# Flamingo block: cross-attention, top-k token graph mixing, and two expert layers

A Trainium2 kernel in raw Bass, and a series of changes to it. Each change is traced through the code, then its result is given.

The kernel handles 1024 tokens as eight tiles of 128 rows, in two halves of `HT` = 4 tiles, and each engine runs its own instruction stream. The tensor engine fills PSUM banks, ACT copies and activates, VectorE does the row statistics, the top-k `find` rounds and the gating, and the pool engine does `rsqrt`, the fp16 low halves and the indirect DMAs. After attention, routing and graph mixing, a loop over 32 expert pairs runs on all four engines, with work of the second half placed in chosen turns. Weights and activations are split into an fp16 high part written by ACT and a low part written by the pool or VectorE. Counting semaphores such as `hi_ready`, `rstd_ready` and `x3t_copied` order the hand-overs, a wait naming the count at which the work it depends on has finished.

## The inputs

The reference program's inputs, by name, type and shape:

~~~text
x: float32 [4, 256, 256]
ctx_512: float32 [4, 256, 64]
g_xattn: float32 [2]
g_ffn: float32 [2]
L0_xattn_W_k: float32 [64, 64]
L0_xattn_b_k: float32 [64]
L0_xattn_ln_gamma: float32 [256]
L0_xattn_ln_beta: float32 [256]
L0_ffn_weight: float32 [256, 256]
L0_ffn_scale: float32 [256]
L0_ffn_expert_masks: float32 [32, 256, 256]
L0_ffn_router_w: float32 [32, 256]
L1_xattn_Wq: float32 [64, 64]
L1_xattn_Wk: float32 [64, 64]
L1_xattn_gamma_raw: float32 []
L1_ffn_gate_w: float32 [64, 256]
L1_ffn_gu_w: float32 [64, 128, 256]
L1_ffn_dp_w: float32 [64, 256, 64]
L1_ffn_sh_gate_w: float32 [64, 256]
L1_ffn_sh_up_w: float32 [64, 256]
L1_ffn_sh_down_w: float32 [256, 64]
L1_ffn_sh_gate1_w: float32 [1, 256]
~~~

## The kernel

This version passes the check below. Parts that the changes do not touch are left out, as marked.

~~~python
from contextlib import ExitStack
import concourse.bass as bass
from concourse import mybir
ALU = mybir.AluOpType
ACT = mybir.ActivationFunctionType
F32 = mybir.dt.float32
F16 = mybir.dt.float16
U32 = mybir.dt.uint32
I32 = mybir.dt.int32
AX_X = mybir.AxisListType.X
P = 128
B, S, D = 4, 256, 256
DC = 64
T = B * S // P
HT = T // 2
HN = HT * P
C = D // P
E0 = 32
CAP = 32
SPARE = (HN - 1) // CAP
ROWS = 12
PIECES = ROWS // 2
MB, ME = 8, 4
E1, I1 = 64, 64
PAIRS = E1 // 2
NS = PAIRS + 1
WS = 4
TOPK = int(S * 0.3)
NEG = -3.0e38
EPS = 1e-5
EPS_SIM = 1e-6
SIM_SCALE = D ** -0.5
# ... lines 33 to 40 left out
    def need(self, step):
        self.engine.wait_ge(self.sem, step)
def flamingo_block(nc, x, ctx_t, g_xattn, g_ffn, wk_t, b_k, ln_gamma, ln_beta, w0_t, scale0, masks_t,
                   router_t, wq1_t, wk1_t, gamma_raw, gate_t, gu_t, dp_t, shg_t, shu_t, shd_t, shgate_t, out):
    with ExitStack() as stack:
        def sb(name, shape, dt=F32):
            return stack.enter_context(nc.sbuf_tensor(name, shape, dt))
        def sem(name):
            return stack.enter_context(nc.semaphore(name))
        X = sb("X", [P, T, D])
        XN = sb("XN", [P, T, D])
        Z = sb("Z", [P, T, D])
        SIM = sb("SIM", [P, T, S])
# ... lines 54 to 121 left out
        NR = 9
# ... lines 123 to 147 left out
        bank = [stack.enter_context(nc.psum_tensor(f"bank{j}", [P, 512], F32)) for j in range(8)]
# ... lines 149 to 179 left out
        pool_step, dve_step, act_step = sem("pool_step"), sem("dve_step"), sem("act_step")
        gates_done = sem("gates_done")
        var_ready, rstd_ready = sem("var_ready"), sem("rstd_ready")
        mask_ready = sem("mask_ready")
        proj_ready, proj_copied = sem("proj_ready"), sem("proj_copied")
        kvc_ready, gram_ready, gram_copied = sem("kvc_ready"), sem("gram_ready"), sem("gram_copied")
        xt0_ready, xt0_copied, sim_ready = sem("xt0_ready"), sem("xt0_copied"), sem("sim_ready")
        mean_ready, router_set, x1_ready = sem("mean_ready"), sem("router_set"), sem("x1_ready")
        nmr_ready, zr_ready = sem("nmr_ready"), sem("zr_ready")
        learned_ready = sem("learned_ready")
        learned_added = sem("learned_added")
        mix_ready, mixed = sem("mix_ready"), sem("mixed")
        sim_used, z_ready, exp_ready = sem("sim_used"), sem("z_ready"), sem("exp_ready")
        sim1_ready, sim1_copied = sem("sim1_ready"), sem("sim1_copied")
        xn_ready, xnt_ready, xnt_copied = sem("xn_ready"), sem("xnt_ready"), sem("xnt_copied")
        logits_ready, max_ready, exp0_ready = sem("logits_ready"), sem("max_ready"), sem("exp0_ready")
        oh_ready, rank_ready, spare_ready = sem("oh_ready"), sem("rank_ready"), sem("spare_ready")
        prior_ready, started_ready, owner_ready = sem("prior_ready"), sem("started_ready"), sem("owner_ready")
        owner_set, slot_ready, rank_read = sem("owner_set"), sem("slot_ready"), sem("rank_read")
        row_out = sem("row_out")
# ... lines 200 to 230 left out
        w_d = nc.dram_tensor("token_weights", (2, E1 + 1, HN), F32).ap()
        rows_d = nc.dram_tensor("routed_rows", (ROWS * P, 2 * D), F16).ap()
        y_d = [nc.dram_tensor(f"expert_rows{h}", (ROWS * P, D), F32).ap() for h in range(2)]
# ... lines 234 to 237 left out
        def _(sp):
            def load_row(dst, src, signal):
                sp.dma_start(dst, src.rearrange("(a d) -> a d", a=1).to_broadcast([P, src.shape[0]])
                             ).then_inc(signal, 16)
# ... lines 242 to 247 left out
            def load_spares(h):
                sp.wait_ge(owner_set, h + 1)
                owner = [sp.value_load(spare_e[0:1, h, j:j + 1], min_val=0, max_val=E0 - 1) for j in range(SPARE)]
                sp.wait_ge(mask_ready, MB)
                for j, e in enumerate(owner):
                    sp.dma_start(wov[h][j], m16[:, bass.ds(e, 1), :, :].rearrange("p e c o -> p (e c) o")
# ... lines 254 to 323 left out
        def _(pool):
# ... lines 325 to 334 left out
            nc.gpsimd.affine_select(out=ident16[:, :], in_=ident16[:, :], compare_op=ALU.not_equal, fill=1.0, base=0,
                                    pattern=[[-1, P]], channel_multiplier=1).then_inc(const_set, 1)
            pool.wait_ge(ones16_set, 1)
            nc.gpsimd.affine_select(out=before16[:, :], in_=ones16[:, :], compare_op=ALU.is_gt, fill=0.0, base=0,
                                    pattern=[[1, P]], channel_multiplier=-1).then_inc(const_set, 1)
# ... lines 340 to 345 left out
            count(shift_e[:, :], E0 - 1, -1)
            nc.gpsimd.memset(zero, 0.0).then_inc(zero_set, 1)
            nc.gpsimd.memset(mean_w[:, :], 1.0 / D).then_inc(const_set, 1)
            pool.wait_ge(x_in[1], 16)
            for m in range(MB):
                for c in range(C):
                    nc.gpsimd.dma_start(m16[:, ME * m:ME * (m + 1), c, :], mask_d[:, m, c, :, :]).then_inc(mask_in[m], 16)
            pool.wait_ge(const_set, 1)
            def rsqrt(r, n):
                pool.wait_ge(var_ready, r + 1)
                nc.gpsimd.tensor_tensor(rstd[:, r, 0:n], var_in[:, r, 0:n], minus_half[:, 0:n],
                                        ALU.pow).then_inc(rstd_ready, 1)
            def low_half(q):
                s = q % 2
                pool.wait_ge(hi_ready, q + 1)
                nc.gpsimd.tensor_tensor(gu16[:, q, 1, :, :], stage_gu[s], gu16[:, q, 0, :, :], ALU.subtract)
                nc.gpsimd.tensor_tensor(dp16[:, q, 1, :], stage_dn[s], dp16[:, q, 0, :],
                                        ALU.subtract).then_inc(lo_ready, 1)
            def scatter(h):
                pool.wait_ge(slot_ready, h + 1)
                pool.wait_ge(rows_ready, HT * (h + 1))
                if h == 0:
                    pool.wait_ge(zero_out, 16)
                else:
                    for j in range(3):
                        pool.wait_ge(xs_in[0][j], 16)
                for k in range(HT):
                    nc.gpsimd.indirect_dma_start(
                        out=rows_d, out_offset=bass.IndirectOffsetOnAxis(ap=slot[:, h, k:k + 1], axis=0),
                        in_=rows16[:, HT * h + k, :, :].rearrange("p s n -> p (s n)"), in_offset=None
                    ).then_inc(row_out, 16)
            def gather(h):
                pool.wait_ge(y_out, 16 * PIECES * (h + 1))
                for k in range(HT):
                    nc.gpsimd.indirect_dma_start(
                        out=Z[:, HT * h + k, :], out_offset=None, in_=y_d[h],
                        in_offset=bass.IndirectOffsetOnAxis(ap=slot[:, h, k:k + 1], axis=0)
                    ).then_inc(y_in[HT * h + k], 16)
            rsqrt(0, HT)
            pool.wait_ge(shared_hi, 2)
            nc.gpsimd.tensor_tensor(shared16[:, 1, :, :], shared_stage, shared16[:, 0, :, :],
                                    ALU.subtract).then_inc(shared_set, 1)
            nc.gpsimd.tensor_tensor(shared_dn16[:, 1, :], shared_dn_stage, shared_dn16[:, 0, :],
                                    ALU.subtract).then_inc(shared_set, 1)
            pool.wait_ge(gates_done, 1)
            steps(nc.gpsimd.tensor_scalar(k_mix[:, 2:3], tg[:, 4:5], -0.5, 0.5, ALU.mult, ALU.add))
            m = steps(nc.gpsimd.tensor_scalar(k_mix[:, 3:4], tg[:, 4:5], 0.125, 0.125, ALU.mult, ALU.add))
# ... lines 393 to 396 left out
            def low_rows(t):
                pool.wait_ge(hi16_ready, t + 1)
                nc.gpsimd.tensor_tensor(rows16[:, t, 1, :], XN[:, t, :], rows16[:, t, 0, :],
                                        ALU.subtract).then_inc(rows_ready, 1)
            def add_rows(t):
                pool.wait_ge(zw_ready, t + 1)
                m = steps(nc.gpsimd.tensor_tensor(Z[:, t, :], Z[:, t, :], scale_sb[:, :], ALU.mult))
                steps.need(m)
                nc.gpsimd.tensor_tensor(X[:, t, :], X[:, t, :], Z[:, t, :], ALU.add).then_inc(rows_added, 1)
            def add_learned(t):
                pool.wait_ge(learned_ready, t - HT + 1)
                nc.gpsimd.tensor_tensor(Z[:, t, :], Z[:, t, :], XN[:, t, :], ALU.add).then_inc(learned_added, 1)
            def low_step(n, s, m=P):
                pool.wait_ge(inter_ready, n + 1)
                pool.wait_ge(ihi_ready, n + 1)
                nc.gpsimd.tensor_tensor(inter16[0:m, s, 1, :], inter[0:m, s, :], inter16[0:m, s, 0, :], ALU.subtract
                                        ).then_inc(ilo_ready, 1)
            rsqrt(1, HT)
            low_half(0)
            rsqrt(2, HT)
            low_half(1)
            for t in range(HT):
                low_rows(t)
            scatter(0)
            rsqrt(3, HT)
            low_half(2)
            low_half(3)
            for t in range(HT, T):
                low_rows(t)
            scatter(1)
            gather(0)
            low_half(4)
            pool.wait_ge(late_in, 16 * 4)
            for t in range(HT):
                add_rows(t)
            low_half(5)
            rsqrt(4, HT)
            rsqrt(5, 2)
            rsqrt(6, 2)
            gather(1)
            low_step(0, 1, I1)
            low_step(1, 0)
            for n in range(2, NS):
                low_step(n, (n + 1) % 2)
                if n == 12:
                    rsqrt(7, HT)
                if 4 <= n < 12 and n % 2 == 0:
                    add_rows(HT + (n - 4) // 2)
                if n < PAIRS - 4:
                    low_half(n + 4)
                if 20 <= n < 20 + HT:
                    add_learned(n - 20 + HT)
                if n == 24:
                    rsqrt(8, HT)
        @block.scalar
        def _(act):
            def copy(dst, src, scale=1.0):
                return nc.scalar.activation(dst, src, ACT.Copy, scale=scale)
            act.dma_start(ctx_sb[0:DC, :], ctx_t).then_inc(ctx_in, 16)
            act.dma_start(wqk_sb[:, 0:DC], wq1_t).then_inc(qk_in, 16)
            act.dma_start(wqk_sb[:, DC:], wk1_t).then_inc(qk_in, 16)
            for h in range(2):
                act.wait_ge(proj_ready, h + 1)
# ... lines 460 to 463 left out
            def x_rows(b):
                act.wait_ge(xt0_ready, b + 1)
                if b >= 2:
                    act.wait_ge(sim_ready, b - 1)
                copy(x_t[:, b % 2, :, :].rearrange("p c n -> p (c n)"), ps_tr[b % 2][:, :]).then_inc(xt0_copied, 1)
            def gram_rows(b):
                act.wait_ge(gram_ready, b + 1)
                copy(gram[:, b, :, :].rearrange("p c n -> p (c n)"), ps_gram[b % 2][:, :]).then_inc(gram_copied, 1)
            def scale_rows(h):
                act.wait_ge(rstd_ready, 2 * h + 1)
                for t in range(HT * h, HT * h + HT):
                    act.wait_ge(sim_used, t + 1)
                    copy(Z[:, t, :], Z[:, t, :], rstd[:, 2 * h, t % HT:t % HT + 1]).then_inc(zr_ready, 1)
            def norm_rows(h, *tiles):
                act.wait_ge(nmr_ready, h + 1)
                act.wait_ge(sim_ready, 2 * h + 2)
                for t in tiles:
                    for dst in (rows16[:, t, 0, :], XN[:, t, :]):
                        last = nc.scalar.activation(dst, X[:, t, :], ACT.Identity, bias=nmr[:, t:t + 1],
                                                    scale=rstd[:, 2 * h + 1, t % HT:t % HT + 1])
                    last.then_inc(hi16_ready, 1)
            def mix_rows(h, *tiles):
                act.wait_ge(mix_ready, h + 1)
                for t in tiles:
                    k = t % HT
                    nc.scalar.activation(Z[:, t, :], X[:, t, :], ACT.Identity, bias=mix[:, 2, k:k + 1],
                                         scale=mix[:, 1, k:k + 1]).then_inc(mixed, 1)
            def learned_rows(*tiles):
                for t in tiles:
                    act.wait_ge(adj_ready, t + 1)
                    copy(XN[:, t, :], SIM[:, t, :], k_mix[:, 1:2]).then_inc(learned_ready, 1)
            def softmax_rows(h):
                for t in range(HT * h, HT * h + HT):
                    act.wait_ge(z_ready, h + 1)
                    nc.scalar.activation(Z[:, t, :], Z[:, t, :], ACT.Exp, bias=nmax[:, t:t + 1],
                                         accum_out=den[:, t:t + 1]).then_inc(exp_ready, 1)
            def qk_rows(h):
                for j, dst in enumerate((q_t, k_t)):
                    act.wait_ge(proj_ready, 3 + h)
                    copy(dst, ps_kv[h][j * DC:(j + 1) * DC, :]).then_inc(proj_copied, 1)
            def sim1_rows(h, *ks):
                for k in ks:
# ... lines 506 to 509 left out
            def high_half(q):
# ... lines 511 to 516 left out
                copy(gu16[:, q, 0, :, :], stage_gu[s])
                copy(dp16[:, q, 0, :], stage_dn[s]).then_inc(hi_ready, 1)
            x_rows(0)
            qk_rows(0)
# ... lines 521 to 534 left out
            act.wait_ge(small_in, 16 * 3)
            copy(shared16[:, 0, :, :], shared_stage).then_inc(shared_hi, 1)
            copy(shared_dn16[:, 0, :], shared_dn_stage).then_inc(shared_hi, 1)
            qk_rows(1)
            def router_rows(h):
                for u in (2 * h, 2 * h + 1):
                    act.wait_ge(xnt_ready, u + 1)
                    if u >= 2:
                        act.wait_ge(logits_ready, h)
                    copy(xn_t[:, u % 2, :, :].rearrange("p c n -> p (c n)"), ps_xr[u][:, :]).then_inc(xnt_copied, 1)
            def router_exp(h):
                act.wait_ge(max_ready, h + 1)
# ... lines 547 to 568 left out
            def tanh_rows(h):
                act.wait_ge(rows_ready, HT * (h + 1))
                rows = XN[:, HT * h:HT * h + HT, :].rearrange("p t n -> p (t n)")
                nc.scalar.activation(rows, SIM[:, HT * h:HT * h + HT, :].rearrange("p t n -> p (t n)"), ACT.Tanh,
                                     scale=0.5).then_inc(act_step, 1)
                act.wait_ge(act_step, h + 2)
                nc.scalar.activation(rows, rows, ACT.Copy, bias=1.0).then_inc(th_ready, 1)
# ... lines 576 to 609 left out
            def weigh_rows(*tiles):
                for t in tiles:
                    act.wait_ge(y_in[t], 16)
                    copy(Z[:, t, :], Z[:, t, :], wtop[:, t:t + 1]).then_inc(zw_ready, 1)
# ... lines 614 to 638 left out
            def prep_rows(h):
                if h == 0:
                    act.wait_ge(x3t_ready, 1)
                    copy(xn_t[:, 0, :, :].rearrange("p c n -> p (c n)"), ps_x3t[0][0][:, :]).then_inc(x3t_copied, 1)
                    copy(x16[:, 0, 0, :, 0:256], ps_x3t[0][0][:, :].rearrange("p (c n) -> p c n", c=C)
                         ).then_inc(x16hi_ready, 1)
                    act.wait_ge(x3t_copied, 2)
                    copy(x16[:, 0, 0, :, 256:512], xn_t[:, 1, :, :]).then_inc(x16hi_ready, 1)
                    return
                for u in (2 * h, 2 * h + 1):
                    act.wait_ge(x3t_ready, u + 1)
                    act.wait_ge(x16_ready, u - 1)
                    act.wait_ge(logits1_ready, h)
                    copy(xn_t[:, u % 2, :, :].rearrange("p c n -> p (c n)"), ps_x3t[h][u % 2][:, :]).then_inc(x3t_copied, 1)
                    act.wait_ge(x3t_copied, u + 1)
                    copy(x16[:, h, 0, :, (u % 2) * 256:(u % 2 + 1) * 256], xn_t[:, u % 2, :, :]).then_inc(x16hi_ready, 1)
            def top_rows(h):
                for t in range(4 * h, 4 * h + 4):
# ... lines 657 to 660 left out
            def prep_weights(h):
                act.wait_ge(wt_ready, h + 1)
                copy(w_t[:, h, :], ps_prep[0:E1 + 1, :]).then_inc(wt_copied, 1)
            def silu_step(n, s, m=P):
                act.wait_ge(gate_ready, n + 1)
                if not isinstance(n, int) or n >= 2:
                    act.wait_ge(gated_ready, n - 1)
                if m == I1:
                    copy(up_sh[:, :], ps_gate[s][I1:P, :], 1.0 if n else 0.5).then_inc(up_copied, 1)
                if isinstance(n, int) and n == 0:
                    nc.scalar.activation(silu[0:m, s, :], ps_gate[s][0:m, :], ACT.Tanh, scale=0.5).then_inc(silu_ready, 1)
                    return
                nc.scalar.activation(silu[0:m, s, :], ps_gate[s][0:m, :], ACT.Silu).then_inc(silu_ready, 1)
            def high_step(n, s, m=P):
                act.wait_ge(inter_ready, n + 1)
                if not isinstance(n, int) or n >= 2:
                    act.wait_ge(down_ready, n - 1)
                copy(inter16[0:m, s, 0, :], inter[0:m, s, :]).then_inc(ihi_ready, 1)
            prep_rows(0)
            silu_step(0, 1, I1)
            top_rows(0)
            silu_step(1, 0)
            prep_weights(0)
            high_step(0, 1, I1)
            high_step(1, 0)
            for n in range(2, NS):
                s = (n + 1) % 2
                silu_step(n, s)
                if n == NS - 1:
                    prep_weights(1)
                high_step(n, s)
                if 4 <= n < PAIRS - 4:
                    high_half(n + 4)
                if n == 3:
                    weigh_rows(HT, HT + 1)
                if n == 5:
                    weigh_rows(HT + 2, HT + 3)
                if n == 6:
                    tanh_rows(1)
                if 15 <= n < 15 + HT:
                    mix_rows(1, n + (HT - 15))
                if n == 19:
                    learned_rows(HT, HT + 1)
                if n == 21:
                    learned_rows(HT + 2, HT + 3)
                if n == 26:
                    prep_rows(1)
                if n == 29:
                    top_rows(1)
            silu_step(NS, 0, I1)
            high_step(NS, 0, I1)
            silu_step(NS + 1, 1)
            high_step(NS + 1, 1)
            with act.Fori(0, (PAIRS - 2) // 2) as turn:
# ... lines 715 to 718 left out
            high_step(2 * NS - 1, 0)
        @block.tensor
        def _(pe):
            mm = nc.tensor.matmul
            def keep_busy(n, dst):
                for _ in range(n):
                    mm(dst.rearrange("p (a b) -> p a b", a=4), ones16[:, :],
                       ones16[:, None, :].to_broadcast([P, 4, P]), start=True, stop=True)
            pe.wait_ge(ones16_set, 1)
            keep_busy(12, bank[7][:, :])
            pe.wait_ge(ones_set, 1)
            pe.wait_ge(ctx_in, 16)
            pe.wait_ge(attn_in, 32)
            for h in range(2):
                mm(ps_kv[h][0:DC, :], wk_sb[:, :], ctx_sb[:, h * 512:(h + 1) * 512], start=True, stop=True
                   ).then_inc(proj_ready, 1)
            pe.wait_ge(const_set, 9)
            def transpose_x(b):
                pe.wait_ge(x_in[b], 16)
                if b >= 2:
                    pe.wait_ge(xt0_copied, b - 1)
                for c in range(C):
                    for k in range(2):
                        last = nc.tensor.transpose(ps_tr[b % 2][:, c * 256 + k * P:c * 256 + (k + 1) * P],
                                                   X[:, 2 * b + k, c * P:(c + 1) * P], ident[:, :])
                last.then_inc(xt0_ready, 1)
            def gram_of(b):
                pe.wait_ge(kvc_ready, b // 2 + 1)
                if b >= 2:
                    pe.wait_ge(sim1_copied, b - 1)
                for c in range(C):
                    last = mm(ps_gram[b % 2][:, c * S:(c + 1) * S], kvc_t[:, b * S + c * P:b * S + (c + 1) * P],
                              kv_t[:, b * S:(b + 1) * S], start=True, stop=True)
                last.then_inc(gram_ready, 1)
            def similar(b):
                pe.wait_ge(xt0_copied, b + 1)
                pe.wait_ge(gram_copied, b + 1)
                for k in range(2):
                    for c in range(C):
                        last = mm(ps_sim[b][:, k * S:(k + 1) * S], x_t[:, b % 2, c, k * P:(k + 1) * P],
                                  gram[:, b, c, :], start=(c == 0), stop=(c == C - 1))
                last.then_inc(sim_ready, 1)
            def router_mean():
                pe.wait_ge(router_in, 16)
                pe.wait_ge(proj_copied, 2)
                for c in range(C):
                    last = mm(ps_mean[:, 0:E0], mean_w[:, :], router_sb[:, c, :], start=(c == 0), stop=(c == C - 1))
                last.then_inc(mean_ready, 1)
# ... lines 767 to 773 left out
            def sim1(h, *ks):
                pe.wait_ge(proj_copied, 4 + 2 * h)
                for k in ks:
                    pe.wait_ge(gram_copied, 2 * h + k + 1)
                    if h == 1:
                        pe.wait_ge(sim_used, 2 * (k + 3))
                    for i in range(2):
                        last = mm(ps_sim1[k][:, i * 256:(i + 1) * 256], q_t[:, k * S + i * P:k * S + (i + 1) * P],
                                  k_t[:, k * S:(k + 1) * S], start=True, stop=True)
                    last.then_inc(sim1_ready, 1)
            transpose_x(0)
            qk(0)
            gram_of(0)
            transpose_x(1)
            gram_of(1)
            sim1(0, 0)
            similar(0)
            similar(1)
            sim1(0, 1)
            gram_of(2)
            gram_of(3)
            router_mean()
            transpose_x(2)
            transpose_x(3)
            similar(2)
            similar(3)
            qk(1)
            def router_x(us):
                for u in us:
                    pe.wait_ge(x1_ready, 2 * u + 2)
                    if u == 0:
# ... lines 805 to 849 left out
            def routed_x(h, p):
                n = PIECES * h + p
                if p % 2 == 0:
                    pe.wait_ge(xs_in[h][p // 2], 16)
                if n < 2:
                    pe.wait_ge(sim1_copied, 3 + n)
                else:
                    pe.wait_ge(xt_copied, n - 1)
                for k in range(2):
                    for c in range(C):
                        for s in range(2):
                            i = (k * C + c) * 2 + s
                            last = nc.tensor.transpose(ps_xt[p % 2][:, i * P:(i + 1) * P],
                                                       xs16[h][:, 2 * p + k, s * D + c * P:s * D + (c + 1) * P],
                                                       ident16[:, :])
                last.then_inc(xt_ready, 1)
            def experts(h, p, *ks):
                n = PIECES * h + p
                pe.wait_ge(mask_ready, min(2 * p + 2, MB))
                if n < 2:
                    pe.wait_ge(proj_copied, 6)
                    pe.wait_ge(router_set, 1)
                    pe.wait_ge(xnt_copied, 2)
                else:
                    pe.wait_ge(y_copied, n - 1)
                if p == E0 // 8:
                    pe.wait_ge(wov_in[h], 16 * SPARE)
                pe.wait_ge(xt_copied, n + 1)
                for k in ks or (0, 1):
                    for i in range(2 * C):
                        c, s = i // 2, i % 2
                        for j in range(4):
                            e = 4 * (2 * p + k) + j
                            w = m16[:, e, c, :] if e < E0 else wov[h][min(e - E0, SPARE - 1)][:, c, :]
                            last = mm(ps_y[p % 2][CAP * j:CAP * (j + 1), k * D:(k + 1) * D],
                                      xT[:, h, 2 * p + k, c, s, CAP * j:CAP * (j + 1)], w,
                                      start=(i == 0), stop=(i == 2 * C - 1), skip_group_check=True)
                if k == 1:
                    last.then_inc(y_ready, 1)
            def symmetric(h, k, *parts):
                dst = ps_sym[h][k]
                for j in parts or (0, 1):
                    pe.wait_ge(adj_ready, 4 * h + 2 * k + j + 1)
                    if h == 0 and j == 0:
                        pe.wait_ge(xnt_copied, 4)
                        pe.wait_ge(rank_read, 2)
                        pe.wait_ge(owner_set, 2)
                    if h == 1:
                        pe.wait_ge(wt_copied, 1)
                    rows = SIM[:, 4 * h + 2 * k + j, :]
                    if h == 1:
                        for i in range(2):
                            last = nc.tensor.transpose(dst[:, i * S + j * P:i * S + (j + 1) * P],
                                                       rows[:, i * P:(i + 1) * P], ident[:, :])
                        if j == 1:
                            last.then_inc(sym_ready, 1)
                        continue
                    mm(dst[:, j * S:(j + 1) * S], ident[:, :], rows, start=(j == 0), stop=True, skip_group_check=True)
                    for i in range(2):
                        last = mm(dst[:, i * S + j * P:i * S + (j + 1) * P], rows[:, i * P:(i + 1) * P], ident[:, :],
                                  start=False, stop=True, skip_group_check=True)
                    if j == 1:
                        last.then_inc(sym_ready, 1)
            def prep_x3t(h, *us):
                for u in us or (2 * h, 2 * h + 1):
                    pe.wait_ge(xn3_ready, 2 * u + 2)
                    for c in range(C):
                        for k in range(2):
                            last = nc.tensor.transpose(ps_x3t[h][u % 2][:, c * 256 + k * P:c * 256 + (k + 1) * P],
                                                       XN[:, 2 * u + k, c * P:(c + 1) * P], ident[:, :])
                    last.then_inc(x3t_ready, 1)
            def prep_logits(h):
                pe.wait_ge(x3t_copied, 2 * h + 2)
                pe.wait_ge(late_in, 16 * 4)
# ... lines 924 to 933 left out
            SPLIT = ((0, 0), (0, 1), (1, 0))
# ... lines 935 to 991 left out
            def pair_step(h, q, j):
                if h == 0:
                    pe.wait_ge(lo_ready, q + (j + 1))
                if not (h == 0 and isinstance(q, int) and q + j == 0):
                    slots_free(q + (h * NS + 1 + j))
                project(q + (h * NS + 1 + j), (j + h) % 2, q + j, h)
# ... lines 998 to 1021 left out
            experts(0, 3, 1)
            routed_x(0, 5)
            owners(1)
            experts(0, 4, 0)
            owners_of(1)
            experts(0, 4, 1)
            experts(0, 5)
            routed_x(1, 0)
            routed_x(1, 1)
            experts(1, 0)
            routed_x(1, 2)
            experts(1, 1)
            routed_x(1, 3)
            experts(1, 2)
            symmetric(0, 0)
            routed_x(1, 4)
            experts(1, 3)
            routed_x(1, 5)
            symmetric(0, 1, 0)
            experts(1, 4)
            symmetric(0, 1, 1)
            experts(1, 5)
            keep_busy(8, bank[0][:, :])
            prep_x3t(0, 0)
            keep_busy(3, bank[5][:, :])
            prep_x3t(0, 1)
            prep_logits(0)
            shared_step(0)
            pair_step(0, 0, 0)
            pair_step(0, 0, 1)
            prep_wt(0)
            keep_busy(3, bank[0][:, :])
            first_weights(0, I1)
            first_weights(1)
            for n in range(3, NS):
# ... lines 1057 to 1085 left out
        def _(dve):
# ... lines 1087 to 1089 left out
            ROUNDS = -(-TOPK // 8)
# ... lines 1091 to 1108 left out
            used = [0]
            def find(n):
                for _ in range(n):
                    next(finder, None)
                    used[0] += 1
# ... lines 1114 to 1135 left out
            def tiles_of(h):
                return list(range(HT * h, HT * h + HT))
# ... lines 1138 to 1193 left out
            def attend(h):
                tiles = tiles_of(h)
                a, z = tiles[0], tiles[-1] + 1
                dve.wait_ge(exp_ready, z)
                m = steps(v.reciprocal(rden[:, a:z], den[:, a:z]))
                steps.need(m)
                m = steps(v.tensor_scalar(rden[:, a:z], rden[:, a:z], tg[:, 0:1], None, ALU.mult))
                steps.need(m)
                for t in tiles:
                    v.scalar_tensor_tensor(X[:, t, :], Z[:, t, :], rden[:, t:t + 1], X[:, t, :],
                                           ALU.mult, ALU.add).then_inc(x1_ready, 1)
                norm_request(tiles, [X[:, t, :] for t in tiles], 1.0, EPS, wait=lambda t: dve.wait_ge(x1_ready, t + 1))
            def attended(h):
                tiles = tiles_of(h)
                a, z = tiles[0], tiles[-1] + 1
                r = 2 * h + 1
                dve.wait_ge(rstd_ready, r + 1)
                v.scalar_tensor_tensor(nmr[:, a:z], mv[:, a:z, 0], -1.0, rstd[:, r, :], ALU.mult, ALU.mult
                                       ).then_inc(nmr_ready, 1)
# ... lines 1213 to 1241 left out
            def assign_owners(h):
                dve.wait_ge(prior_ready, h + 1)
                m = steps(v.tensor_tensor(shifted[:, :], shift_e[:, :], ps_prior, ALU.add))
                steps.need(m)
                v.tensor_scalar(started16[:, :], spare_no[:, :], ps_prior_e, None, ALU.is_ge).then_inc(started_ready, 1)
            def assign_slots(h):
# ... lines 1248 to 1258 left out
                v.scalar_tensor_tensor(slot[:, h, :], place[:, :], float(CAP), rank_off[:, 0, :],
                                       ALU.mult, ALU.add).then_inc(slot_ready, 1)
            def set_owners(h):
                dve.wait_ge(owner_ready, h + 1)
                v.tensor_scalar(spare_e[0:1, h, :], ps_owner[0:1, :], -1.0, None, ALU.add).then_inc(owner_set, 1)
                dve.wait_ge(slot_ready, h + 1)
                dve.wait_ge(owner_set, h + 1)
                v.tensor_copy(place[:, :], idxf[:, :]).then_inc(rank_read, 1)
            def weights_of_rows(h):
                a, z = HT * h, HT * h + HT
                dve.wait_ge(exp0_ready, h + 1)
                m = steps(v.reciprocal(wtop[:, a:z], den1[:, a:z]))
                steps.need(m)
                rows_mark[0] = steps(v.tensor_scalar(wtop[:, a:z], wtop[:, a:z], tg[:, 2:3], None, ALU.mult))
# ... lines 1273 to 1276 left out
            def rows_stats(t):
                dve.wait_ge(rows_added, t + 1)
                m = steps(moments(X[:, t, :], t))
                steps.need(m)
                rows_mark[0] = steps(v.bn_aggr(mv[:, t, :], bn[:, t, :]))
# ... lines 1282 to 1287 left out
            def rows_affine(h):
                r = rows_mark[1]
                a, z = HT * h, HT * h + HT
                dve.wait_ge(rstd_ready, r + 1)
                m = steps(v.tensor_scalar(mix[:, 0, :], rstd[:, r, :], k_mix[:, 0:1], None, ALU.mult))
                steps.need(m)
                steps(v.scalar_tensor_tensor(mix[:, 2, :], mv[:, a:z, 0], -1.0, mix[:, 0, :], ALU.mult, ALU.mult))
                v.tensor_scalar(mix[:, 1, :], mix[:, 0, :], 1.0, None, ALU.add).then_inc(mix_ready, 1)
            def rows_mix(h, *tiles):
                for t in tiles or tiles_of(h):
                    dve.wait_ge(mixed, t + 1)
                    dve.wait_ge(sym_ready, t // 2 + 1)
                    if h == 1:
                        dve.wait_ge(learned_added, t - HT + 1)
                    row = ps_sym[h][t % HT // 2][:, (t % 2) * D:(t % 2 + 1) * D]
                    rows_mark[0] = steps(v.scalar_tensor_tensor(X[:, t, :], row, k_mix[:, 1:2], Z[:, t, :],
                                                                ALU.mult, ALU.add))
            pair_asked = [0, 0]
            def rows_mixed(h):
                for u in range(2):
                    r = asked[0]
                    asked[0] += 1
                    a = HT * h + 2 * u
# ... lines 1311 to 1325 left out
                    pair_asked[u] = r
            def copy_turned():
                dve.wait_ge(x3t_ready, 2)
                v.tensor_copy(xn_t[:, 1, :, :].rearrange("p c n -> p (c n)"), ps_x3t[0][1][:, :]).then_inc(x3t_copied, 1)
            def rows_normalise(h):
                dve.wait_ge(adj_ready, HT * (h + 1))
                normalise(rows_mark[1], h, xn3_ready)
            def pair_normalise(u):
                dve.wait_ge(adj_ready, HT)
                dve.wait_ge(rstd_ready, pair_asked[u] + 1)
                for k in range(2):
                    t = 2 * u + k
                    v.tensor_scalar(XN[:, t, :], X[:, t, :], mv[:, t, 0:1], rstd[:, pair_asked[u], k:k + 1],
                                    ALU.subtract, ALU.mult).then_inc(xn3_ready, 1)
            def lows(h, *us):
                for u in us or (2 * h, 2 * h + 1):
                    if h == 0:
                        dve.wait_ge(x3t_copied, u + 1)
                    dve.wait_ge(x16hi_ready, u + 1)
                    a, z = (u % 2) * 256, (u % 2 + 1) * 256
                    v.tensor_tensor(x16[:, h, 1, :, a:z], xn_t[:, u % 2, :, :], x16[:, h, 0, :, a:z],
                                    ALU.subtract).then_inc(x16_ready, 1)
            top_mark = {}
            def top_find(h):
# ... lines 1350 to 1357 left out
                for k in range(HT):
                    top_mark[k] = steps(v.match_replace(rep[:, k, :], top[:, k, :], lg[:, k, 0:E1], NEG))
            def top_weigh(h):
                tiles = tiles_of(h)
                a, z = tiles[0], tiles[-1] + 1
# ... lines 1363 to 1371 left out
                for k, t in enumerate(tiles):
                    v.tensor_scalar(w1[:, k, 0:E1], ex1[:, k, :], rden[:, t:t + 1], None, ALU.mult
                                    ).then_inc(w1_ready, 1)
            def mask_weights(m):
                dve.wait_ge(mask_in[m], 16 * C)
                w = m16[:, ME * m:ME * (m + 1), :, :]
                for c in range(C):
                    last = v.tensor_tensor(w[:, :, c, :], w[:, :, c, :], tern16[:, c, None, :].to_broadcast([P, ME, D]),
                                           ALU.mult)
                last.then_inc(mask_ready, 1)
# ... lines 1382 to 1392 left out
            dve.wait_ge(const_set, 9)
            v.tensor_copy(pick[:, :, :], ident[0:E1 + 1, 0:2, None].to_broadcast([E1 + 1, 2, I1])).then_inc(pick_set, 1)
            find(6)
            dve.wait_ge(norm_in, 16 * 2)
            similarity(0)
            mask_weights(0)
            similarity_rows(0)
            dve.wait_ge(mean_ready, 1)
            v.tensor_tensor(router_c[:, :, :], router_sb[:, :, :], ps_mean[:, None, 0:E0].to_broadcast([P, C, E0]),
                            ALU.subtract).then_inc(router_set, 1)
            dve.wait_ge(gates_done, 1)
            find(4)
            attend(0)
            similarity(1)
            attended(0)
            dve.wait_ge(const_set, 9)
            choose(0)
            find(5)
            assign_spares(0)
            find(1)
            assign_owners(0)
            assign_slots(0)
            set_owners(0)
            similarity_rows(1)
            for m in range(1, MB):
                mask_weights(m)
            attend(1)
            weights_of_rows(0)
            find(2)
            attended(1)
            find(10)
            choose(1)
            find(4)
            assign_spares(1)
            find(2)
            assign_owners(1)
            assign_slots(1)
            find(2)
            set_owners(1)
            weights_of_rows(1)
            need_of = 2 * ROUNDS - 1
            seen = 0
            def thresholds(n):
                nonlocal seen
                for _ in range(n):
                    find(1)
                    if used[0] == (seen + 1) * need_of:
                        adjacency(seen)
                        seen += 1
# ... lines 1442 to 1449 left out
            rows_stats(2)
            thresholds(2)
            rows_stats(3)
            rows_ask(0)
            thresholds(3)
            dve.wait_ge(factors_set, 1)
            rows_affine(0)
            thresholds(3)
            rows_mixed(0)
            pair_normalise(0)
            find(1)
            pair_normalise(1)
            find(1)
            lows(0, 0)
            copy_turned()
            find(2)
            lows(0, 1)
            find(2)
            top_find(0)
            def gate_step(n, s, m=P):
                dve.wait_ge(up_ready, n + 1)
                dve.wait_ge(silu_ready, n + 1)
                if m == I1:
                    dve.wait_ge(up_copied, n // NS + 1)
                if isinstance(n, int) and n == 0:
                    half = steps(v.scalar_tensor_tensor(silu[0:m, s, :], silu[0:m, s, :], 1.0, ps_gate[s][0:m, :],
                                                        ALU.add, ALU.mult))
                    steps.need(half)
                up = up_sh[:, :] if m == I1 else ps_up[s][:, :]
                v.tensor_tensor(gated[0:m, s, :], silu[0:m, s, :], up, ALU.mult).then_inc(gated_ready, 1)
# ... lines 1480 to 1494 left out
            def gate_up(n, s, m=P, first=False, slot=None, loads=None):
                gate_step(n, s, m)
                weigh_step(n, s, m, first, slot, loads)
            def low_step(n, s, m=P):
                dve.wait_ge(inter_ready, n + 1)
                dve.wait_ge(ihi_ready, n + 1)
                v.tensor_tensor(inter16[0:m, s, 1, :], inter[0:m, s, :], inter16[0:m, s, 0, :], ALU.subtract
                                ).then_inc(ilo1_ready, 1)
            def final(h):
                dve.wait_ge(bank_done, 1) if h else dve.wait_ge(down_ready, NS)
                for k in range(HT):
                    t = HT * h + k
                    if h and k == HT // 2:
                        dve.wait_ge(down_ready, 2 * NS)
                    v.scalar_tensor_tensor(X[:, t, :], ps_down[k // 2][:, (k % 2) * D:(k % 2 + 1) * D], tg[:, 3:4],
                                           X[:, t, :], ALU.mult, ALU.add).then_inc(out_ready, 1)
            gate_step(0, 1, I1)
            top_weigh(0)
            gate_step(1, 0)
            weigh_step(0, 1, I1, first=True)
            weigh_step(1, 0, first=True)
            for n in range(2, NS):
                s = (n + 1) % 2
                gate_up(n, s)
                find(3 if 6 <= n < 14 or n == 15 else 4)
                if 6 <= n < 14 and n % 2 == 0:
                    rows_stats(HT + (n - 6) // 2)
                if n == 12:
                    rows_ask(1)
                if n == 15:
                    rows_affine(1)
                if n == 23:
                    rows_mix(1, HT, HT + 1)
                if n == 24:
# ... lines 1529 to 1555 left out
def kernel(**inputs):
# ... lines 1557 to 1579 left out
    for name, w in laid.items():
        w = np.ascontiguousarray(w)
        arrays[f"in_{name}"] = w
        args.append(nc.dram_tensor(f"in_{name}", w.shape, mybir.dt.from_np(w.dtype), kind="ExternalInput").ap())
    out = nc.dram_tensor("out", (B, S, D), F32, kind="ExternalOutput").ap()
# ... lines 1585 to 1588 left out
~~~

## The check

Each version is built for the chip and then run in the instruction-level simulator with its race detector on. The run must end, and the outputs must be finite and agree with the reference within bounds. A version can fail by a data race (a PSUM bank conflict among them), a semaphore race, a deadlock, NaN or inf, wrong values, a read of memory that it has not written, or a refusal by the build. The simulator fills memory that was never written with NaN and refuses most reads of bytes that still belong to an earlier tile.

## Change 1, to the kernel above

~~~diff
--- before.py
+++ after.py
@@ -186,8 +186,6 @@
         xt0_ready, xt0_copied, sim_ready = sem("xt0_ready"), sem("xt0_copied"), sem("sim_ready")
         mean_ready, router_set, x1_ready = sem("mean_ready"), sem("router_set"), sem("x1_ready")
         nmr_ready, zr_ready = sem("nmr_ready"), sem("zr_ready")
-        learned_ready = sem("learned_ready")
-        learned_added = sem("learned_added")
         mix_ready, mixed = sem("mix_ready"), sem("mixed")
         sim_used, z_ready, exp_ready = sem("sim_used"), sem("z_ready"), sem("exp_ready")
         sim1_ready, sim1_copied = sem("sim1_ready"), sem("sim1_copied")
@@ -403,9 +401,6 @@
                 m = steps(nc.gpsimd.tensor_tensor(Z[:, t, :], Z[:, t, :], scale_sb[:, :], ALU.mult))
                 steps.need(m)
                 nc.gpsimd.tensor_tensor(X[:, t, :], X[:, t, :], Z[:, t, :], ALU.add).then_inc(rows_added, 1)
-            def add_learned(t):
-                pool.wait_ge(learned_ready, t - HT + 1)
-                nc.gpsimd.tensor_tensor(Z[:, t, :], Z[:, t, :], XN[:, t, :], ALU.add).then_inc(learned_added, 1)
             def low_step(n, s, m=P):
                 pool.wait_ge(inter_ready, n + 1)
                 pool.wait_ge(ihi_ready, n + 1)
@@ -444,8 +439,6 @@
                     add_rows(HT + (n - 4) // 2)
                 if n < PAIRS - 4:
                     low_half(n + 4)
-                if 20 <= n < 20 + HT:
-                    add_learned(n - 20 + HT)
                 if n == 24:
                     rsqrt(8, HT)
         @block.scalar
@@ -488,10 +481,6 @@
                     k = t % HT
                     nc.scalar.activation(Z[:, t, :], X[:, t, :], ACT.Identity, bias=mix[:, 2, k:k + 1],
                                          scale=mix[:, 1, k:k + 1]).then_inc(mixed, 1)
-            def learned_rows(*tiles):
-                for t in tiles:
-                    act.wait_ge(adj_ready, t + 1)
-                    copy(XN[:, t, :], SIM[:, t, :], k_mix[:, 1:2]).then_inc(learned_ready, 1)
             def softmax_rows(h):
                 for t in range(HT * h, HT * h + HT):
                     act.wait_ge(z_ready, h + 1)
@@ -699,10 +688,6 @@
                     tanh_rows(1)
                 if 15 <= n < 15 + HT:
                     mix_rows(1, n + (HT - 15))
-                if n == 19:
-                    learned_rows(HT, HT + 1)
-                if n == 21:
-                    learned_rows(HT + 2, HT + 3)
                 if n == 26:
                     prep_rows(1)
                 if n == 29:
@@ -897,13 +882,6 @@
                     if h == 1:
                         pe.wait_ge(wt_copied, 1)
                     rows = SIM[:, 4 * h + 2 * k + j, :]
-                    if h == 1:
-                        for i in range(2):
-                            last = nc.tensor.transpose(dst[:, i * S + j * P:i * S + (j + 1) * P],
-                                                       rows[:, i * P:(i + 1) * P], ident[:, :])
-                        if j == 1:
-                            last.then_inc(sym_ready, 1)
-                        continue
                     mm(dst[:, j * S:(j + 1) * S], ident[:, :], rows, start=(j == 0), stop=True, skip_group_check=True)
                     for i in range(2):
                         last = mm(dst[:, i * S + j * P:i * S + (j + 1) * P], rows[:, i * P:(i + 1) * P], ident[:, :],
@@ -1297,8 +1275,6 @@
                 for t in tiles or tiles_of(h):
                     dve.wait_ge(mixed, t + 1)
                     dve.wait_ge(sym_ready, t // 2 + 1)
-                    if h == 1:
-                        dve.wait_ge(learned_added, t - HT + 1)
                     row = ps_sym[h][t % HT // 2][:, (t % 2) * D:(t % 2 + 1) * D]
                     rows_mark[0] = steps(v.scalar_tensor_tensor(X[:, t, :], row, k_mix[:, 1:2], Z[:, t, :],
                                                                 ALU.mult, ALU.add))
@@ -1401,7 +1377,8 @@
             v.tensor_tensor(router_c[:, :, :], router_sb[:, :, :], ps_mean[:, None, 0:E0].to_broadcast([P, C, E0]),
                             ALU.subtract).then_inc(router_set, 1)
             dve.wait_ge(gates_done, 1)
-            find(4)
+            mask_weights(1)
+            find(2)
             attend(0)
             similarity(1)
             attended(0)
@@ -1414,15 +1391,15 @@
             assign_slots(0)
             set_owners(0)
             similarity_rows(1)
-            for m in range(1, MB):
+            for m in range(2, MB):
                 mask_weights(m)
             attend(1)
             weights_of_rows(0)
             find(2)
             attended(1)
-            find(10)
+            find(7)
             choose(1)
-            find(4)
+            find(2)
             assign_spares(1)
             find(2)
             assign_owners(1)
@@ -1456,16 +1433,15 @@
             rows_affine(0)
             thresholds(3)
             rows_mixed(0)
-            pair_normalise(0)
+            find(3)
+            rows_normalise(0)
+            find(3)
+            copy_turned()
             find(1)
-            pair_normalise(1)
-            find(1)
-            lows(0, 0)
-            copy_turned()
-            find(2)
-            lows(0, 1)
+            lows(0)
             find(2)
             top_find(0)
+            top_weigh(0)
             def gate_step(n, s, m=P):
                 dve.wait_ge(up_ready, n + 1)
                 dve.wait_ge(silu_ready, n + 1)
@@ -1516,7 +1492,7 @@
             for n in range(2, NS):
                 s = (n + 1) % 2
                 gate_up(n, s)
-                find(3 if 6 <= n < 14 or n == 15 else 4)
+                find(3 if 5 <= n < 17 else 4)
                 if 6 <= n < 14 and n % 2 == 0:
                     rows_stats(HT + (n - 6) // 2)
                 if n == 12:
~~~

The change removes the `learned_rows`/`add_learned` path, builds the second half's `ps_sym` like the first, and reorders `VectorE` work, replacing `pair_normalise` with `rows_normalise(0)` and adding a `top_weigh(0)` call. Two things are to be checked: whether `rows_normalise(0)` reads the `rstd` rows that `rows_mixed(0)` requested, and whether `w1` and `w1_ready` stay correct for their consumers with `top_weigh(0)` called at both places.

`rows_mixed(0)` draws one request number per pair: it loops `for u in range(2)`, advances `asked[0]` and ends with `pair_asked[u] = r`. The pool answers with `rsqrt(5, 2)` and `rsqrt(6, 2)`, two columns in each of two rows. `rows_normalise(0)` passes the single number `rows_mark[1]`, so one row is named for four tiles. If it is still the row that `rows_affine(0)` read through `rows_mark[1]`, `rsqrt(4, HT)` has written all four of its columns, and the fault is one of values. Each `top_weigh(0)` raises `w1_ready` once per tile, so two calls give 8 instead of 4, and the second rewrites `w1`. Values are compared only at the end, and both calls stand behind `lows(0)` in VectorE's stream.

For `u = 0`, `lows(0)` waits for `x3t_copied` >= 1 and reads `xn_t[:, 0, :, :]`, which `prep_rows(0)` writes on ACT. `copy_turned()` now stands ahead of it, waits only for `x3t_ready` >= 2, and increments the same `x3t_copied`. Either engine's increment can therefore supply the 1. The wait no longer identifies the write it guards.

Verdict: it fails with a semaphore race.

Result: the version failed with a semaphore race.

~~~text
SemaphoreRace: DVE (I-4578) waits for semaphore $203 x3t_copied >= 1, which can be met by Activation (I-1567) (incremented it to 1) and also by DVE (I-4574) (incremented it to 2): on hardware the wait may pass after either.
~~~

## Change 2, to the kernel above

This one passes the check and is taken as given; a later change starts from it.

~~~diff
--- before.py
+++ after.py
@@ -186,8 +186,6 @@
         xt0_ready, xt0_copied, sim_ready = sem("xt0_ready"), sem("xt0_copied"), sem("sim_ready")
         mean_ready, router_set, x1_ready = sem("mean_ready"), sem("router_set"), sem("x1_ready")
         nmr_ready, zr_ready = sem("nmr_ready"), sem("zr_ready")
-        learned_ready = sem("learned_ready")
-        learned_added = sem("learned_added")
         mix_ready, mixed = sem("mix_ready"), sem("mixed")
         sim_used, z_ready, exp_ready = sem("sim_used"), sem("z_ready"), sem("exp_ready")
         sim1_ready, sim1_copied = sem("sim1_ready"), sem("sim1_copied")
@@ -403,9 +401,6 @@
                 m = steps(nc.gpsimd.tensor_tensor(Z[:, t, :], Z[:, t, :], scale_sb[:, :], ALU.mult))
                 steps.need(m)
                 nc.gpsimd.tensor_tensor(X[:, t, :], X[:, t, :], Z[:, t, :], ALU.add).then_inc(rows_added, 1)
-            def add_learned(t):
-                pool.wait_ge(learned_ready, t - HT + 1)
-                nc.gpsimd.tensor_tensor(Z[:, t, :], Z[:, t, :], XN[:, t, :], ALU.add).then_inc(learned_added, 1)
             def low_step(n, s, m=P):
                 pool.wait_ge(inter_ready, n + 1)
                 pool.wait_ge(ihi_ready, n + 1)
@@ -444,8 +439,6 @@
                     add_rows(HT + (n - 4) // 2)
                 if n < PAIRS - 4:
                     low_half(n + 4)
-                if 20 <= n < 20 + HT:
-                    add_learned(n - 20 + HT)
                 if n == 24:
                     rsqrt(8, HT)
         @block.scalar
@@ -488,10 +481,6 @@
                     k = t % HT
                     nc.scalar.activation(Z[:, t, :], X[:, t, :], ACT.Identity, bias=mix[:, 2, k:k + 1],
                                          scale=mix[:, 1, k:k + 1]).then_inc(mixed, 1)
-            def learned_rows(*tiles):
-                for t in tiles:
-                    act.wait_ge(adj_ready, t + 1)
-                    copy(XN[:, t, :], SIM[:, t, :], k_mix[:, 1:2]).then_inc(learned_ready, 1)
             def softmax_rows(h):
                 for t in range(HT * h, HT * h + HT):
                     act.wait_ge(z_ready, h + 1)
@@ -699,10 +688,6 @@
                     tanh_rows(1)
                 if 15 <= n < 15 + HT:
                     mix_rows(1, n + (HT - 15))
-                if n == 19:
-                    learned_rows(HT, HT + 1)
-                if n == 21:
-                    learned_rows(HT + 2, HT + 3)
                 if n == 26:
                     prep_rows(1)
                 if n == 29:
@@ -897,13 +882,6 @@
                     if h == 1:
                         pe.wait_ge(wt_copied, 1)
                     rows = SIM[:, 4 * h + 2 * k + j, :]
-                    if h == 1:
-                        for i in range(2):
-                            last = nc.tensor.transpose(dst[:, i * S + j * P:i * S + (j + 1) * P],
-                                                       rows[:, i * P:(i + 1) * P], ident[:, :])
-                        if j == 1:
-                            last.then_inc(sym_ready, 1)
-                        continue
                     mm(dst[:, j * S:(j + 1) * S], ident[:, :], rows, start=(j == 0), stop=True, skip_group_check=True)
                     for i in range(2):
                         last = mm(dst[:, i * S + j * P:i * S + (j + 1) * P], rows[:, i * P:(i + 1) * P], ident[:, :],
@@ -1297,8 +1275,6 @@
                 for t in tiles or tiles_of(h):
                     dve.wait_ge(mixed, t + 1)
                     dve.wait_ge(sym_ready, t // 2 + 1)
-                    if h == 1:
-                        dve.wait_ge(learned_added, t - HT + 1)
                     row = ps_sym[h][t % HT // 2][:, (t % 2) * D:(t % 2 + 1) * D]
                     rows_mark[0] = steps(v.scalar_tensor_tensor(X[:, t, :], row, k_mix[:, 1:2], Z[:, t, :],
                                                                 ALU.mult, ALU.add))
@@ -1516,7 +1492,7 @@
             for n in range(2, NS):
                 s = (n + 1) % 2
                 gate_up(n, s)
-                find(3 if 6 <= n < 14 or n == 15 else 4)
+                find(3 if 5 <= n < 17 else 4)
                 if 6 <= n < 14 and n % 2 == 0:
                     rows_stats(HT + (n - 6) // 2)
                 if n == 12:
~~~

## Change 3, on top of change 2

~~~diff
--- before.py
+++ after.py
@@ -420,27 +420,26 @@
                 low_rows(t)
             scatter(1)
             gather(0)
-            low_half(4)
             pool.wait_ge(late_in, 16 * 4)
             for t in range(HT):
                 add_rows(t)
+            rsqrt(4, HT)
+            rsqrt(5, HT)
+            gather(1)
+            low_half(4)
             low_half(5)
-            rsqrt(4, HT)
-            rsqrt(5, 2)
-            rsqrt(6, 2)
-            gather(1)
             low_step(0, 1, I1)
             low_step(1, 0)
             for n in range(2, NS):
                 low_step(n, (n + 1) % 2)
-                if n == 12:
-                    rsqrt(7, HT)
-                if 4 <= n < 12 and n % 2 == 0:
-                    add_rows(HT + (n - 4) // 2)
+                if n == 10:
+                    rsqrt(6, HT)
+                if 4 <= n < 4 + HT:
+                    add_rows(n)
                 if n < PAIRS - 4:
                     low_half(n + 4)
                 if n == 24:
-                    rsqrt(8, HT)
+                    rsqrt(7, HT)
         @block.scalar
         def _(act):
             def copy(dst, src, scale=1.0):
~~~

The change reorders the `pool` stream, moving `low_half(4)` and `add_rows` and replacing the two half-width `rsqrt` calls with one full-width call, with later calls renumbered. Two things are to be checked: whether `rstd_ready` reaches the count `pair_normalise(1)` awaits before `low_step(0, 1, I1)` blocks on `inter_ready`, and whether every column of `var_in` that `rsqrt(5, HT)` reads has been written.

`pair_normalise(1)` waits for `pair_asked[1] + 1`, which is 7, since requests 5 and 6 are the two pairs. The pool now gives `rsqrt(4, HT)` and `rsqrt(5, HT)`, so `rstd_ready` stands at 6 when `low_step(0, 1, I1)` blocks; `rsqrt(6, HT)` sits in turn 10. That step needs `ihi_ready` from `high_step(0, 1, I1)`, behind `prep_rows(0)` on ACT. `prep_rows(0)` waits for `x3t_copied` >= 2, whose VectorE increment is `copy_turned()`, behind `pair_normalise(1)`. The circle is closed, but it lies after `rsqrt(5, HT)` in the pool's stream.

`rows_mixed(0)` still makes one request per pair, with `a = HT * h + 2 * u` and its own `r`. `pair_normalise` uses columns `k` = 0 and 1 of that row, and the version it starts from reads `var_in[:, 5, 0:2]`. The new call waits for `var_ready` >= 6, which the first pair's request gives, then reads `var_in[:, 5, 0:4]`. The second pair belongs to row 6, so columns 2 and 3 of row 5 were never written when the pool reads them.

Verdict: it reads memory that it has not written, or goes out of bounds.

Result: the version read memory that it had not written, or went out of bounds.

~~~text
RuntimeError: Attempt to read data for sbuf tensor var_in (id: 47) accessed memory that's partially uninitialized
~~~

## Change 4, to the kernel above

~~~diff
--- before.py
+++ after.py
@@ -689,7 +689,7 @@
                 if n == NS - 1:
                     prep_weights(1)
                 high_step(n, s)
-                if 4 <= n < PAIRS - 4:
+                if n < PAIRS - 4:
                     high_half(n + 4)
                 if n == 3:
                     weigh_rows(HT, HT + 1)
@@ -697,12 +697,8 @@
                     weigh_rows(HT + 2, HT + 3)
                 if n == 6:
                     tanh_rows(1)
-                if 15 <= n < 15 + HT:
-                    mix_rows(1, n + (HT - 15))
-                if n == 19:
-                    learned_rows(HT, HT + 1)
-                if n == 21:
-                    learned_rows(HT + 2, HT + 3)
+                if n == 14:
+                    mix_rows(1)
                 if n == 26:
                     prep_rows(1)
                 if n == 29:
@@ -725,7 +721,7 @@
                     mm(dst.rearrange("p (a b) -> p a b", a=4), ones16[:, :],
                        ones16[:, None, :].to_broadcast([P, 4, P]), start=True, stop=True)
             pe.wait_ge(ones16_set, 1)
-            keep_busy(12, bank[7][:, :])
+            keep_busy(10, bank[7][:, :])
             pe.wait_ge(ones_set, 1)
             pe.wait_ge(ctx_in, 16)
             pe.wait_ge(attn_in, 32)
@@ -789,10 +785,10 @@
             sim1(0, 0)
             similar(0)
             similar(1)
+            router_mean()
             sim1(0, 1)
             gram_of(2)
             gram_of(3)
-            router_mean()
             transpose_x(2)
             transpose_x(3)
             similar(2)
~~~

The change starts the loop's `high_half` calls two turns earlier, issues `mix_rows(1)` once, drops the `learned_rows` calls, shortens the first `keep_busy`, and moves `router_mean` earlier. Two things are to be checked: whether `mix_rows(1)` without tile arguments still increments `mixed` for every second-half tile that `rows_mix` awaits, and whether `learned_ready` still reaches the counts that `add_learned` awaits.

`mix_rows(h, *tiles)` loops `for t in tiles` with no default, so `mix_rows(1)` issues only a wait for `mix_ready` >= 2 and adds nothing to `mixed`. That wait sits in ACT turn 14. `rows_affine(1)` raises the count in VectorE turn 15, behind a gate step awaiting `silu_ready` >= 16 from ACT turn 15, so the two block each other. The removed `learned_rows` calls gave `learned_ready` four increments; `add_learned` awaits 1 to 4 from pool turn 20.

Turn 2 comes first. The old loop ran `high_half(8)` to `high_half(31)`, 24 of the 32 `hi_ready` increments that `low_half(31)` awaits, so pieces 0 to 7 are converted ahead of it. Turn 2 now repeats `high_half(6)` after `high_step(n, s)`, rewriting `gu16[:, 6, 0, :, :]`. The pool's `low_step` in turn 2 orders it behind `high_step` through `ihi_ready` >= 3. `low_half(6)` then waits for `hi_ready` >= 7, already met by the first conversion. Its read of `gu16[:, 6, 0, :, :]` is unordered against the rewrite.

Verdict: it fails with a data race.

Result: the version failed with a data race.

~~~text
RaceCondition: Single-core race (core 0)
READ(gu16) without proper synchronization with prior op WRITE(gu16) which is Activation instruction #159, but this READ is only synchronized with Activation instructions through #158.
Prior Instruction I-1609 : ACT Activation wait:S[stage_in0]>=128 out=[dt.float16@gu16_set+6144:[[32768, 128], [1, 512]]] in=[dt.float32@stage_set:[[1536, 128], [1, 512]], 0, 1, 0] func=ActivationFunctionType.Copy 
Current Instruction I-1129 :  PL TensorTensor wait:S[hi_ready]>=7 out=[dt.float16@gu16_set+6656:[[32768, 128], [1, 512]]] in=[dt.float32@stage_set:[[1536, 128], [1, 512]], dt.float16@gu16_set+6144:[[32768, 128], [1, 512]]] op=AluOpType.subtract 
~~~
